# A change to a kernel

A Trainium2 kernel in raw Bass. Each change is traced through the code before it is run; then its result is given, and at the end why.

## The inputs

From the reference program:

~~~python
kernel_name = 'mk_vit_tower_cls_d1_tok_img768_r4_64a31e'
~~~

The reference program's inputs, by name, type and shape:

~~~text
x: float32 [4, 3, 512, 192]
cls_tok: float32 [1, 1, 192]
L0_tok_freq_bands: float32 [6]
L0_tok_W: float32 [192, 6912]
L0_attn_Wq: float32 [192, 64]
L0_attn_Wk: float32 [192, 64]
L0_attn_Wv: float32 [192, 192]
L0_attn_Wf: float32 [192, 64]
L0_attn_bf: float32 [64]
L0_attn_Wo: float32 [192, 192]
L0_attn_gamma: float32 [192]
L0_attn_beta: float32 [192]
L0_ffn_router_w: float32 [192, 8]
L0_ffn_w_gate: float32 [8, 192, 192]
L0_ffn_w_up: float32 [8, 192, 192]
L0_ffn_w_down: float32 [8, 192, 192]
L0_ffn_ws_gate: float32 [192, 768]
L0_ffn_ws_up: float32 [192, 768]
L0_ffn_ws_down: float32 [768, 192]
L0_ffn_sg_w: float32 [192, 1]
L0_ffn_sg_b: float32 [1]
~~~

## The kernel

This version passes the check below. Parts that the changes do not touch are left out, as marked.

~~~python
from contextlib import ExitStack
import numpy as np
import concourse.bass as bass
from concourse import mybir
F32 = mybir.dt.float32
F32R = mybir.dt.float32r
BF16 = mybir.dt.bfloat16
I32 = mybir.dt.int32
ALU = mybir.AluOpType
ACT = mybir.ActivationFunctionType
AX_X = mybir.AxisListType.X
P = 128
# ... lines 13 to 16 left out
DB = D - P
NF = 6
M = 64
NE = 8
HS = 768
NCS = HS // P
NT = T // P
J = C3 * D
JC = J // P
NG = 2 * JC + 1
SLOTS = 3
CLS = 2
NR = NE + 2
NTOK = B * T + CLS
NBLK = B * NT + 1
NQ = B * NCS
NQB = 20
NTILE = (2 * NTOK - NE) // P + NE
XD = D + DB
ROW = XD + 2
C_DEST, C_GATE = XD, XD + 1
GROUPS = (1, 2, 4, 5, 5, 5, 7, 5, 5)
NXS = 22
NYR = 4
EP = 4
SP_ = 2
LNS = 14
TOPS = 12
GSTEPS = 3
PSTEPS = 20
RSQRT_SEED = float(0x5F3759DF)
TWO_PI = float(np.float32(2.0 * np.pi))
HALF_PI = float(np.float32(0.5 * np.pi))
LN_EPS = 1e-5
DEN_EPS = 1e-6
MAX_ODDS = float(np.float32(1e6) - np.float32(1.0))
CLIP = 20.0
FAR = 1e30
TOK = ((0, 1), (2, 3))
DN0, RT, A0, A1, A2 = 3, 4, 5, 6, 7
XT, GU, HT, YB = (5, 6), (0, 1), 7, 2
# ... lines 58 to 64 stand in the diff
                     ("rank", NE), ("o_a", D), ("o_b", D), ("dest", 2 * NBLK), ("iota", NTILE)):
    PACK[name_] = (sum(n for _, n in PACK.values()), cols_)
PACKED = sum(n for _, n in PACK.values())
def build(nc, xT, wT, freqs, cls_tok, packed, wsa, wsb, wds, wea, web, wdea, wdeb, blank, slots, ydram, out):
    with ExitStack() as ctx:
        def sb(name, shape, dt=F32):
            return ctx.enter_context(nc.sbuf_tensor(name, shape, dt))
        def sem(name):
            return ctx.enter_context(nc.semaphore(name))
        with ExitStack() as first:
            w_tok = first.enter_context(nc.sbuf_tensor("w_tok", [P, NG, 2 * 3, D], F32))
            feat = first.enter_context(nc.sbuf_tensor("feat", [P, SLOTS, 6, T], F32))
            x = first.enter_context(nc.sbuf_tensor("x", [P, JC + 1, T], F32))
        e_hi, e_lo, e_b = (sb(n, [P, NE, 2 * D], F32R) for n in ("e_hi", "e_lo", "e_b"))
        sr = sb("sr", [P, 2, D])
        yr = sb("yr", [P, NYR, D])
        with ExitStack() as second:
            raw_a = second.enter_context(nc.sbuf_tensor("raw_a", [P, NE, 2 * D], F32))
            raw_b = second.enter_context(nc.sbuf_tensor("raw_b", [P, NE, 2 * D], F32))
        with ExitStack() as third:
            xs = third.enter_context(nc.sbuf_tensor("xs", [P, NXS, ROW], F32))
            wd_ea = third.enter_context(nc.sbuf_tensor("wd_ea", [P, NE, D], F32))
            wd_eb = third.enter_context(nc.sbuf_tensor("wd_eb", [P, NE, D], F32))
        yin = sb("yin", [P, 2, B, NT, D])
        pad = sb("pad", [P, SLOTS * 6 * T - 2 * B * NT * D])
        s_ring = sb("s_ring", [P, 2, T])
        hid_ring = sb("hid_ring", [P, 3, T])
        pack = sb("pack", [P, PACKED])
        def part(name, lo=0, hi=P):
            c0, n = PACK[name]
            return pack[lo:hi, c0:c0 + n]
        wqk_a, wff_a, wv_a, wo_a, gb_a = (part(n) for n in ("qk_a", "ff_a", "v_a", "o_a", "gb_a"))
        wqk_b, wff_b, wv_b, wo_b = (part(n, DB, P) for n in ("qk_b", "ff_b", "v_b", "o_b"))
        gb_b, neg_bf, sgb = part("gb_b", 0, DB), part("neg_bf"), part("sgb")
        ident, causal = part("ident"), part("causal")
        rank = part("rank")
        iota = part("iota", 0, 1)
        dest = part("dest").bitcast(I32).rearrange("p (c n) -> p c n", c=2)
        wr_raw = part("wr").rearrange("p (h n) -> p h n", h=2)
        wra_hi, wra_lo, wrb = (sb(n, [P, NR], F32R) for n in ("wra_hi", "wra_lo", "wrb"))
# ... lines 105 to 107 left out
        one = sb("one", [P, 1])
# ... lines 109 to 119 left out
        with nc.sbuf_tensor("r", [P, 7, T], F32) as r:
# ... lines 121 to 131 left out
        X23 = sb("X23", [P, 2, 4, T], F32R)
        h_c = sb("h_c", [CLS, 1, D])
        xn_c = sb("xn_c", [CLS, 1, D])
        xc = sb("xc", [P, 4, CLS], F32R)
        ht_cls = sb("ht_cls", [P, NCS * CLS])
        state = sb("state", [M, D + 1])
        s_c = sb("s_c", [P, 1])
        st, mv = sb("st", [P, NT, 6]), sb("mv", [P, NT, 2])
        ve, y, ya = sb("ve", [P, NT]), sb("y", [P, NT]), sb("ya", [P, NT])
        den, rden = sb("den", [P, NT]), sb("rden", [P, NT])
        lg, lg2 = sb("lg", [P, NT, NE + 1]), sb("lg2", [P, NT, NE])
        top = sb("top", [P, 4, NT])
        key = sb("key", [P, NT, NE])
        oh1, oh2 = sb("oh1", [P, NT + 1, NE]), sb("oh2", [P, NT + 1, NE])
        oh12 = sb("oh12", [P, NT + 1, NE], BF16)
        dz, ez, iz = sb("dz", [P, NT, 2]), sb("ez", [P, NT, 2]), sb("iz", [P, NT, 2])
        om, p2 = sb("om", [P, NT]), sb("p2", [P, NT])
        alpha = sb("alpha", [P, NBLK])
        rks = sb("rks", [P, NT + 2, NE])
        cnt, nbk, dold, nxt = sb("cnt", [P, NE]), sb("nbk", [P, NE]), sb("dold", [P, NE]), sb("nxt", [P, 1])
        aft, nba, new = sb("aft", [P, NE]), sb("nba", [P, NE]), sb("new", [P, NE])
        nbi = sb("nbi", [P, NE], I32)
        incl, excl, gap, dd = sb("incl", [P, NE]), sb("excl", [P, NE]), sb("gap", [P, NE]), sb("dd", [P, NE])
        th, base, grow = sb("th", [P, NE]), sb("base", [P, NE]), sb("grow", [P, NE])
        slot, past = sb("slot", [P, NT + 1, NE]), sb("past", [P, NT + 1, NE])
        sl1, sl2 = sb("sl1", [P, NT + 1, NE]), sb("sl2", [P, NT + 1, NE])
        posf = sb("posf", [P, NT + 1, 2])
        posi = sb("posi", [P, 2, NT + 1, 2], I32)
        em_z, em_r, em_w = sb("em_z", [1, NTILE, NE - 1]), sb("em_r", [1, NTILE]), sb("em_w", [1, NTILE])
        emap, emapi = sb("emap", [1, NTILE]), sb("emapi", [1, NTILE], I32)
        ps = ctx.enter_context(nc.psum_tensor("ps", [P, 8, 512], F32))
        R_E, R_PHI, R_S, R_P, R_C, R_QK, R_K = range(7)
        at = r[:, 0:4, :]
        xt_b = r[DB:P, R_K, :]
        names = """w_small f_in ws_in wds_in wde_in cls_in blank_in split_hi split_done router_split consts_ok
            n_ready r_raw r_ready sin_ready tok_group
            h_ready ln_step xn_ready xpose1 xta_ready xtb_ready qk_psum f_psum v01_psum v23_psum v_ready
            e_ready ee_ready odds_ready oddsc_ready s_ready scan_ready c_ready p_ready phi_ready
            qk_ready k_in at_psum at_diag at_rest state_psum state_ready av_psum den_ready rden_ready hh_ready hn_ready
            xpose2 nta_ready ntb_ready wo_psum h2_ready xn2_ready xpose3 xh_ready xl_ready
# ... lines 172 to 178 stand in the diff
        S = {n: sem(n) for n in names.split()}
        (w_small, f_in, ws_in, wds_in, wde_in, cls_in, blank_in, split_hi, split_done, router_split, consts_ok,
         n_ready, r_raw, r_ready, sin_ready, tok_group,
         h_ready, ln_step, xn_ready, xpose1, xta_ready, xtb_ready, qk_psum, f_psum, v01_psum, v23_psum, v_ready,
         e_ready, ee_ready, odds_ready, oddsc_ready, s_ready, scan_ready, c_ready, p_ready, phi_ready,
         qk_ready, k_in, at_psum, at_diag, at_rest, state_psum, state_ready, av_psum, den_ready, rden_ready, hh_ready, hn_ready,
         xpose2, nta_ready, ntb_ready, wo_psum, h2_ready, xn2_ready, xpose3, xh_ready, xl_ready,
# ... lines 186 to 192 stand in the diff
        wt_in = [sem(f"wt_in{k}") for k in range(NG)]
        xc_in = [sem(f"xc_in{k}") for k in range(JC + 1)]
        xs_in = [sem(f"xs_in{g}") for g in range(len(GROUPS))]
        yscat = [sem(f"yscat{i}") for i in range(NYR)]
        y_in = [sem(f"y_in{b}") for b in range(B)]
        def width(a):
            cls = a == 0
            return (CLS, CLS, 1) if cls else (T, P, NT)
        def residual(a):
            return h_c[:, :, :] if a == 0 else H[:, a - 1, :, :]
        def normed(a):
            return xn_c if a == 0 else xn
        def payload(a, copy=0):
            t = pay_b if copy else pay_a[1 if a == 0 else a % 2]
            return t[0:CLS, NT:NT + 1, :] if a == 0 else t[:, 0:NT, :]
        def operands(a):
            if a == 0:
                return [xc[:, i, :] for i in range(4)]
            return [(X01, X23)[(a - 1) // 2][:, (a - 1) % 2, i, :] for i in range(4)]
        def choice(a):
            TP = width(a)[1]
            lo, hi = (NT, NT + 1) if a == 0 else (0, NT)
            return oh1[0:TP, lo:hi, :], oh2[0:TP, lo:hi, :]
        def alphas(a):
            TP = width(a)[1]
            return alpha[0:TP, NBLK - 1:NBLK] if a == 0 else alpha[0:TP, (a - 1) * NT:a * NT]
        def ranked(a):
            return NT + 1 if a == 1 else NT
        def scattered(a):
            return 16 * 2 * (a * NT + 1)
        def rank_place(a):
            return (RT, P) if a <= 2 else (A2, 0)
        def logit_bank(a):
            return A0 if a == B else RT
        def score_place(j):
            return ((A2, 0), (A1, 0), (A0, 0), (A0, 2 * P))[j]
        def x_block(k):
            return k // 2 if k < 2 * JC else JC
        def x_parts(k):
            return 16 if k < 2 * JC else 32
# ... lines 233 to 243 left out
        def _(sp):
            def load_x(b, k):
                sem_ = xc_in[k]
                if k < JC:
                    sp.dma_start(x[:, k, :], xT[b, k * P:(k + 1) * P, :]).then_inc(sem_, 16)
                else:
                    for half in range(2):
                        sp.dma_start(x[half * DB:(half + 1) * DB, k, :], xT[b, JC * P:J, :]).then_inc(sem_, 16)
            def load_wt(k):
                if k < 2 * JC:
                    j0 = (k // 2) * P
                    src = wT[j0:j0 + P, :, :].rearrange("j (c q i) o -> j c q (i o)", c=2, q=2)[:, :, k % 2, :]
                    sp.dma_start(w_tok[:, k, :, :].rearrange("p (c i) o -> p c (i o)", c=2), src).then_inc(wt_in[k], 16)
                else:
                    for half in range(2):
                        src = wT[JC * P:J, :, :].rearrange("j (c f) o -> j c f o", f=2)[:, :, half, :]
                        sp.dma_start(w_tok[half * DB:(half + 1) * DB, k, :, :], src).then_inc(wt_in[k], 16)
            for half in range(2):
                sp.dma_start(f_col[half * DB:(half + 1) * DB, :],
                             freqs[half:half + 1, :].to_broadcast([DB, NF + 3])).then_inc(f_in, 16)
            load_x(0, 0)
            load_wt(0)
            sp.dma_start(h_c[:, 0, :], cls_tok[0:1, :].to_broadcast([CLS, D])).then_inc(cls_in, 16)
            load_wt(1)
            sp.dma_start(pack[:, :], packed).then_inc(w_small, 16)
            for k in range(2, NG):
                if k % 2 == 0:
                    load_x(0, x_block(k))
                load_wt(k)
            sp.dma_start(raw_sa[:, :], wsa).then_inc(ws_in, 16)
            sp.dma_start(raw_sb[:, :], wsb).then_inc(ws_in, 16)
            def next_x(a):
                for k in range(JC + 1):
                    sp.wait_ge(r_ready, NG * a + min(2 * k + 2, NG))
                    load_x(a + 1, k)
            next_x(0)
            sp.dma_start(slots, blank).then_inc(blank_in, 16)
            sp.dma_start(w_down[:, :, :].rearrange("p c d -> p (c d)"), wds).then_inc(wds_in, 16)
            next_x(1)
            next_x(2)
            sp.wait_ge(tok_group, NG * B)
            for p in range(EP):
                cut = slice(p * NE // EP, (p + 1) * NE // EP)
                cols = slice(cut.start * 2 * D, cut.stop * 2 * D)
                sp.dma_start(raw_a[:, cut, :].rearrange("p e n -> p (e n)"), wea[:, cols]).then_inc(eraw_in, 16)
                sp.dma_start(raw_b[:, cut, :].rearrange("p e n -> p (e n)"), web[:, cols]).then_inc(eraw_in, 16)
            sp.wait_ge(esplit_done, EP)
            sp.dma_start(wd_ea[:, :, :].rearrange("p e d -> p (e d)"), wdea).then_inc(wde_in, 16)
            sp.dma_start(wd_eb[:, :, :].rearrange("p e d -> p (e d)"), wdeb).then_inc(wde_in, 16)
            sp.wait_ge(scat, scattered(B))
            s = 0
            for g, n in enumerate(GROUPS):
                if s >= NXS:
                    last = s + n - 1 - NXS
                    for i in range(NYR):
                        sp.wait_ge(yscat[i], 16 * (last // NYR + 1))
                sp.dma_start(xs[:, s % NXS:s % NXS + n, :],
                             slots[s * P:(s + n) * P, :].rearrange("(s p) c -> p s c", p=P)).then_inc(xs_in[g], 16)
                s += n
            for i in range(NYR):
                sp.wait_ge(yscat[i], 16 * len(range(i, NTILE, NYR)))
            for b in range(B):
                for c in range(2):
                    lo = c * NTOK + b * T
                    sp.dma_start(yin[:, c, b, :, :],
                                 ydram[lo:lo + T, :].rearrange("(i p) d -> p i d", p=P)).then_inc(y_in[b], 16)
            for c in range(2):
                lo = c * NTOK + B * T
                sp.dma_start(y_cls[:, c, :], ydram[lo:lo + CLS, :]).then_inc(yc_in, 16)
            def store(b):
                sp.wait_ge(final_ready, b + 1)
                sp.dma_start(out[b, 1:T + 1, :].rearrange("(i p) d -> p i d", p=P), H[:, b, :, :]).then_inc(out_dma, 16)
            for b in range(B - 1):
                store(b)
            sp.wait_ge(finalc_ready, 1)
            for b in range(B):
                sp.dma_start(out[b, 0:1, :], h_c[0:1, 0, :]).then_inc(clsout_dma, 16)
            store(B - 1)
            sp.wait_ge(out_dma, 16 * B)
            sp.wait_ge(clsout_dma, 16 * B)
        @block.gpsimd
        def _(pool):
            def rounds(a, k):
                q = NG * a + k
                if not (q < SLOTS):
                    pool.wait_ge(tok_group, q - SLOTS + 1)
                if a == 0 and k == 0:
                    pool.wait_ge(f_in, 32)
                pool.wait_ge(xc_in[x_block(k)], x_parts(k) * (a + 1))
                for i in range(3):
                    fi = f_index(k, i)
                    ins = pool.tensor_scalar(feat[:, k % SLOTS, i, :].bitcast(I32), x[:, x_block(k), :],
                                             f_col[:, fi:fi + 1], 1.0, ALU.mult, ALU.mult)
                ins.then_inc(n_ready, 1)
            def second_payload(a):
                pool.wait_ge(xn2_ready, a + 1)
                if a >= 2:
                    pool.wait_ge(scat, scattered(a - 1))
                for a_ in ((0, 1) if a == 1 else (a,)):
                    TP, nt = width(a_)[1:]
                    b0 = NBLK - 1 if a_ == 0 else (a_ - 1) * NT
                    one_, two_ = payload(a_), payload(a_, 1)
                    pool.tensor_copy(two_[:, :, 0:XD], one_[:, :, 0:XD])
                    for c, p_ in enumerate((one_, two_)):
                        ins = pool.tensor_copy(p_[:, :, C_DEST].bitcast(I32), dest[0:TP, c, b0:b0 + nt])
                ins.then_inc(payb_ready, 1)
            def scatter(a, t):
                if t == 0:
                    pool.wait_ge(blank_in, 16)
                    pool.wait_ge(payb_ready, a)
                    pool.wait_ge(gates_ready, a + 1)
                    pool.wait_ge(slots_ready, a)
                TP = CLS if t == NT else P
                for c in range(2):
                    idx = posi[0:TP, a % 2, t, c:c + 1]
                    pool.indirect_dma_start(slots, bass.IndirectOffsetOnAxis(ap=idx, axis=0),
                                            (pay_a[a % 2], pay_b)[c][0:TP, t, :], None).then_inc(scat, 16)
            def y_scatter(s):
                pool.wait_ge(ry_ready, s + 1)
# ... lines 363 to 368 stand in the diff
                    if b >= 2:
                        if k == 1:
                            second_payload(b - 1)
                        for t in {6: (0,), 7: (1, 2), 8: (3, 4)}.get(k, ()):
                            if t < ranked(b - 1):
                                scatter(b - 1, t)
# ... lines 375 to 380 stand in the diff
            for s in range(NTILE):
                y_scatter(s)
        @block.scalar
        def _(act):
            def sines(a, k, halves=(0, 1)):
                q = NG * a + k
                if 0 in halves:
                    act.wait_ge(r_ready, q + 1)
                    act.activation(feat[:, k % SLOTS, 0:3, :], feat[:, k % SLOTS, 0:3, :], ACT.Sin,
                                   scale=TWO_PI).then_inc(sin_ready, 1)
                if 1 in halves:
                    act.activation(feat[:, k % SLOTS, 3:6, :], feat[:, k % SLOTS, 3:6, :], ACT.Sin,
                                   bias=half_pi[:, :], scale=-TWO_PI).then_inc(sin_ready, 1)
            def take_h(b):
                act.wait_ge(tok_group, NG * (b + 1))
                if b == 0:
                    act.wait_ge(split_done, SP_)
                for i in range(2):
                    ins = act.activation(H[:, b, 2 * i:2 * i + 2, :].rearrange("p a b -> p (a b)"),
                                         ps[:, TOK[b % 2][i], 0:2 * D], ACT.Copy)
                ins.then_inc(h_ready, 1)
            def attn1(a):
                W, TP, nt = width(a)
                act.wait_ge(xpose1, a + 1)
                act.activation(xt_a[:, 0:W], ps[:, A0, 0:W], ACT.Copy).then_inc(xta_ready, 1)
            def take_v(a, i):
                W, TP, nt = width(a)
                if i == 0:
                    act.wait_ge(v01_psum, a + 1)
                else:
                    act.wait_ge(v23_psum, a)
                n = min(2, nt)
                ins = act.activation(v[0:TP, 2 * i:2 * i + n, 0:D],
                                     ps[0:TP, (A1, A0)[i], 0:n * D].rearrange("p (t d) -> p t d", d=D), ACT.Copy)
                if nt == 1 or i == 1:
                    ins.then_inc(v_ready, 1)
            def odds(a):
                W, TP, nt = width(a)
                act.wait_ge(f_psum, a + 1)
                act.activation(r[:, R_S, 0:W], ps[:, A0, 0:W], ACT.Exp, bias=neg_bf[:, :],
# ... lines 421 to 477 left out
            def split_hi_piece(p):
                act.wait_ge(ws_in, 32)
                n = NCS * 2 * P // SP_
                cut, cols = slice(p * NCS // SP_, (p + 1) * NCS // SP_), slice(p * n, (p + 1) * n)
                act.activation(wa_hi[:, cut, :, :].rearrange("p c t n -> p (c t n)"), raw_sa[:, cols], ACT.Copy)
                act.activation(wb[:, cut, :, :].rearrange("p c t n -> p (c t n)"), raw_sb[:, cols],
                               ACT.Copy).then_inc(split_hi, 1)
            def expert_hi(p):
                act.wait_ge(eraw_in, 32 * EP)
                cut = slice(p * NE // EP, (p + 1) * NE // EP)
                act.activation(e_hi[:, cut, :].rearrange("p e n -> p (e n)"),
                               raw_a[:, cut, :].rearrange("p e n -> p (e n)"), ACT.Copy)
                act.activation(e_b[:, cut, :].rearrange("p e n -> p (e n)"),
                               raw_b[:, cut, :].rearrange("p e n -> p (e n)"), ACT.Copy).then_inc(esplit_hi, 1)
            def tile_high(s):
                act.wait_ge(rxt_psum, s + 1)
                if s >= 2:
                    act.wait_ge(rgu_psum, s - 1)
                act.activation(xhr[:, s % 2, :], ps[:, XT[s % 2], 0:2 * P], ACT.Copy).then_inc(rxh_ready, 1)
            def tile_silu(s):
                act.wait_ge(rgu_psum, s + 1)
                if s >= 2:
                    act.wait_ge(rhid_ready, s - 1)
                act.activation(sr[:, s % 2, :], ps[:, GU[s % 2], 0:D], ACT.Silu).then_inc(rsilu_ready, 1)
# ... lines 502 to 558 left out
            for q in range(NQB):
# ... lines 560 to 582 left out
                if q in Q_SPLIT:
                    expert_hi(Q_SPLIT.index(q))
# ... lines 585 to 597 left out
        def _(dve):
            def layernorm(src, dst, a, which, TP, nt, done, twice=False, parts=(0, 1, 2)):
# ... lines 600 to 621 left out
                if 2 in parts:
                    for i in range(nt):
                        ins = dve.tensor_scalar(dst[0:TP, i, 0:D], src[0:TP, i, 0:D], mv[0:TP, i, 0:1],
                                                y[0:TP, i:i + 1], ALU.subtract, ALU.mult)
                        if twice:
                            ins = dve.tensor_scalar(dst[0:TP, i, D:XD], src[0:TP, i, P:D], mv[0:TP, i, 0:1],
                                                    y[0:TP, i:i + 1], ALU.subtract, ALU.mult)
                    ins.then_inc(done, 1)
            def remainders(a, k):
# ... lines 631 to 633 left out
                for i in range(3):
                    fi = f_index(k, i)
                    ins = dve.scalar_tensor_tensor(feat[:, s, i, :], x[:, x_block(k), :], f_col[:, fi:fi + 1],
                                                   feat[:, s, i, :].bitcast(I32), ALU.mult, ALU.subtract)
# ... lines 638 to 648 left out
            def attn1(a):
                W, TP, nt = width(a)
                dve.wait_ge(xpose1, a + 1)
                dve.tensor_copy(xt_b[:, 0:W], ps[0:DB, A1, 0:W]).then_inc(xtb_ready, 1)
# ... lines 653 to 719 left out
            def attn6(a):
                W, TP, nt = width(a)
                dve.wait_ge(xpose2, a + 1)
                dve.tensor_scalar(xt_b[:, 0:W], ps[0:DB, A2, 0:W], gb_b[:, 0:1], gb_b[:, 1:2], ALU.mult,
# ... lines 724 to 741 left out
            def attn8(a):
# ... lines 743 to 745 left out
                dve.tensor_tensor(xl_a_, ps[:, A2, 0:W], xh_a_.bitcast(F32), ALU.subtract)
                dve.tensor_tensor(xl_b_, ps[:, A1, 0:W], xh_b_.bitcast(F32), ALU.subtract).then_inc(xl_ready, 1)
            def router(a):
# ... lines 749 to 771 left out
                dve.tensor_tensor(dz[0:TP, 0:nt, 0], top[0:TP, 2, 0:nt], top[0:TP, 0, 0:nt], ALU.subtract)
# ... lines 773 to 797 left out
            def places(a, parts=(0, 1, 2)):
# ... lines 799 to 807 left out
                if 0 in parts:
# ... lines 809 to 813 left out
                    next_(dve.tensor_tensor(new[:, :], nba[:, :], nbk[:, :], ALU.subtract))
                    next_(dve.tensor_tensor_scan(incl[:, :], one[:, 0:1].to_broadcast([P, NE]), new[:, :],
                                                 nxt[:, 0:1], ALU.mult, ALU.add))
                    next_(dve.tensor_tensor(excl[:, :], incl[:, :], new[:, :], ALU.subtract))
                    dve.scalar_tensor_tensor(th[:, :], nbk[:, :], float(P), cnt[:, :], ALU.mult, ALU.subtract)
                    dve.scalar_tensor_tensor(base[:, :], cnt[:, :], -1.0, dold[:, :], ALU.add, ALU.add)
                    next_(dve.tensor_tensor(gap[:, :], excl[:, :], nbk[:, :], ALU.subtract))
                    next_(dve.scalar_tensor_tensor(dd[:, :], gap[:, :], float(P), dold[:, :], ALU.mult, ALU.subtract))
# ... lines 822 to 828 left out
                    dve.tensor_reduce(posf[:, 0:n, 0], sl1[:, 0:n, :], AX_X, ALU.add)
                    next_(dve.tensor_reduce(posf[:, 0:n, 1], sl2[:, 0:n, :], AX_X, ALU.add))
                    if a >= 3:
                        dve.wait_ge(scat, scattered(a - 2))
                    ins = dve.tensor_copy(posi[:, a % 2, 0:n, :], posf[:, 0:n, :])
                    ins.then_inc(slots_ready, 1)
                    next_(dve.tensor_copy(cnt[:, :], aft[:, :]))
                if 2 in parts:
                    wide_t = iota.unsqueeze(2).to_broadcast([1, NTILE, NE - 1])
                    firsts = excl[0:1, 1:NE].unsqueeze(1).to_broadcast([1, NTILE, NE - 1])
                    dve.tensor_copy(nbk[:, :], nba[:, :])
                    dve.tensor_copy(nxt[:, :], incl[:, NE - 1:NE])
                    dve.tensor_scalar(em_w[:, :], iota, incl[0:1, NE - 1:NE], -float(NE - 1), ALU.is_ge, ALU.mult)
                    dve.tensor_tensor(em_z[:, :, :], wide_t, firsts, ALU.is_ge)
                    next_(dve.scalar_tensor_tensor(grow[:, :], new[:, :], 0.0, dd[:, :], ALU.is_gt, ALU.mult))
                    next_(dve.tensor_tensor(dold[:, :], dold[:, :], grow[:, :], ALU.add))
                    next_(dve.tensor_reduce(em_r[:, :], em_z[:, :, :], AX_X, ALU.add))
                    next_(dve.tensor_tensor(emap[:, :], emap[:, :], em_w[:, :], ALU.add))
                    next_(dve.tensor_tensor(emap[:, :], emap[:, :], em_r[:, :], ALU.add))
                    if a == B:
                        dve.tensor_copy(emapi[:, :], emap[:, :]).then_inc(emap_ready, 1)
            def hidden(q):
                dve.wait_ge(u_psum, q + 1)
                dve.wait_ge(silu_ready, q + 1)
                if q >= 3:
                    dve.wait_ge(down_ready, q - 2)
                dve.tensor_tensor(hid_ring[:, q % 3, :], s_ring[:, q % 2, :], ps[:, shared_bank(q, 1), :],
                                  ALU.mult).then_inc(hid_ready, 1)
            def finish(f):
                dve.wait_ge(down_ready, NCS * (f + 1))
                for t in range(NT):
                    h_ = H[:, f, t, :]
                    ins = dve.scalar_tensor_tensor(h_, ps[:, DN0 + t // 2, (t % 2) * D:(t % 2 + 1) * D],
                                                   alpha[:, f * NT + t:f * NT + t + 1], h_, ALU.mult, ALU.add)
                ins.then_inc(out_ready, 1)
            def split_piece(p):
                n = NCS * 2 * P // SP_
                cut, cols = slice(p * NCS // SP_, (p + 1) * NCS // SP_), slice(p * n, (p + 1) * n)
                dve.wait_ge(split_hi, p + 1)
                dve.tensor_tensor(wa_lo[:, cut, :, :].rearrange("p c t n -> p (c t n)"), raw_sa[:, cols],
# ... lines 869 to 883 stand in the diff
                    dve.wait_ge(rgu_psum, s - 1)
                dve.tensor_tensor(xlr[:, s % 2, :], ps[:, XT[s % 2], 0:2 * P], xhr[:, s % 2, :].bitcast(F32),
                                  ALU.subtract).then_inc(rxl_ready, 1)
            def tile_hidden(s):
                dve.wait_ge(rsilu_ready, s + 1)
                if s >= 2:
                    dve.wait_ge(rht_psum, s - 1)
                dve.tensor_tensor(hidt[:, s % 2, 0:D], sr[:, s % 2, :], ps[:, GU[s % 2], D:2 * D],
                                  ALU.mult).then_inc(rhid_ready, 1)
            def tile_out(s):
                dve.wait_ge(rdn_psum, s + 1)
                if s >= NYR:
                    dve.wait_ge(yscat[s % NYR], 16 * (s // NYR))
                dve.tensor_scalar(yr[:, s % NYR, :], ps[:, YB, 0:D], xs[:, s % NXS, C_GATE:C_GATE + 1], None,
                                  ALU.mult).then_inc(ry_ready, 1)
            def cls_hidden(n):
                dve.wait_ge(siluc_ready, n + 1)
                u = ps[0:CLS, CLS_UP[n], :].rearrange("p (j h m) -> p j h m", j=2, h=2)
                dve.tensor_tensor(hid_cls[:, n, :, :], s_cls[:, n, :, :], u[:, :, 1, :], ALU.mult).then_inc(hidc_ready, 1)
            def cls_hidden_t():
                dve.wait_ge(htc_psum, 1)
                dve.tensor_copy(ht_cls[:, :], ps[:, CLS_UP[0], 0:NCS * CLS]).then_inc(htc_ready, 1)
            def cls_shared():
                dve.wait_ge(downc_ready, 1)
                dve.scalar_tensor_tensor(h_c[:, 0, :], ps[0:CLS, CLS_UP[1], 0:D], alphas(0)[:, 0:1], h_c[:, 0, :],
                                         ALU.mult, ALU.add).then_inc(sharedc_ready, 1)
                dve.wait_ge(sharedc_ready, 1)
            def flat(t):
                return t.rearrange("p i d -> p (i d)")
            def combine(b):
                dve.wait_ge(y_in[b], 32)
                if b < B - 1:
                    dve.wait_ge(out_ready, b + 1)
                h_ = flat(H[:, b, :, :])
                dve.tensor_tensor(h_, h_, flat(yin[:, 0, b, :, :]), ALU.add).then_inc(done_step, 1)
                dve.wait_ge(done_step, b + 1)
                ins = dve.tensor_tensor(h_, h_, flat(yin[:, 1, b, :, :]), ALU.add)
                if b < B - 1:
                    ins.then_inc(final_ready, 1)
                else:
# ... lines 924 to 954 left out
            dve.tensor_tensor(wra_lo[:, :], wr_raw[:, 0, :], wra_hi[:, :].bitcast(F32), ALU.subtract)
            dve.tensor_tensor(wrb[DB:P, :], wr_raw[DB:P, 1, :], wrb[DB:P, :].bitcast(F32),
                              ALU.subtract).then_inc(router_split, 1)
# ... lines 958 to 1000 left out
                attn6(b)
                if b >= 2:
                    places(b - 1, [2])
                remainders(b, 8)
                attn7(b)
                if b + 1 < B:
                    remainders(b + 1, 0)
                attn8(b)
            attn0(B)
            router(B - 1)
            for q in range(NQB):
                hidden(q)
                if q == 0:
                    gates(B - 1)
                if q == Q_X1:
                    attn1(B)
                if q == Q_QKV:
                    negatives(B)
                    clip_odds(B)
                if q == Q_V23:
                    running_sum(B)
                    weigh_qk(B)
                if q == Q_RK3:
                    places(B - 1, [0, 1])
                if q == Q_SCORES:
                    attn3(B)
                    places(B - 1, [2])
                if q == Q_AV:
                    attn5(B)
                if q == Q_X2:
                    attn6(B)
                if q == Q_WO:
                    attn7(B)
                if q == Q_X3:
                    attn8(B)
                if q == Q_LG:
                    router(B)
                    gates(B)
                if q == Q_RK:
                    places(B, [0, 1])
# ... lines 1041 to 1048 stand in the diff
                    tile_low(i)
                if 1 <= i < NTILE + 1:
                    tile_hidden(i - 1)
                if i >= 3:
                    tile_out(i - 3)
            hidden(NQB)
            for n in range(3):
                cls_hidden(n)
            hidden(NQB + 1)
            cls_hidden_t()
            combine(0)
            hidden(NQB + 2)
            cls_shared()
            combine(1)
            hidden(NQB + 3)
            combine(2)
            cls_combine()
            combine(3)
            dve.wait_ge(down_ready, NQ)
            for t in range(NT):
                h_ = H[:, B - 1, t, :]
                ins = dve.scalar_tensor_tensor(h_, ps[:, DN0 + t // 2, (t % 2) * D:(t % 2 + 1) * D],
                                               alpha[:, (B - 1) * NT + t:(B - 1) * NT + t + 1], h_, ALU.mult, ALU.add)
            ins.then_inc(final_ready, 1)
        @block.tensor
        def _(pe):
            def project(a, k):
                q = NG * a + k
                if a == 0:
                    pe.wait_ge(wt_in[k], x_parts(k))
                elif a >= 2 and k == 0:
                    pe.wait_ge(h_ready, a - 1)
                for i in range(6):
                    if i % 3 == 0:
                        pe.wait_ge(sin_ready, 2 * q + 1 + i // 3)
                    for t in range(NT):
                        ins = pe.matmul(ps[:, TOK[a % 2][t // 2], (t % 2) * D:(t % 2 + 1) * D],
                                        feat[:, k % SLOTS, i, t * P:(t + 1) * P], w_tok[:, k, i, :],
                                        start=(k == 0 and i == 0 and t % 2 == 0), stop=(k == NG - 1 and i == 5),
                                        skip_group_check=True)
                ins.then_inc(tok_group, 1)
            def attn1(a):
# ... lines 1091 to 1095 left out
                for i in range(nt):
                    ins = pe.transpose(ps[0:DB, A1, i * P:i * P + TP], xn_[0:TP, i, P:D], ident[0:TP, 0:TP])
# ... lines 1098 to 1154 left out
            def attn6(a):
# ... lines 1156 to 1160 left out
                for i in range(nt):
                    ins = pe.transpose(ps[0:DB, A2, i * P:i * P + TP], xn_[0:TP, i, P:D], ident[0:TP, 0:TP])
# ... lines 1163 to 1185 left out
            def router(a):
# ... lines 1187 to 1192 left out
                for i in range(nt):
                    o, c = ps[0:TP, logit_bank(a), 16 * i:16 * i + NR], slice(i * P, i * P + TP)
# ... lines 1195 to 1223 left out
            def up_one(q, i):
# ... lines 1225 to 1228 left out
                if i == 1 and q >= 1:
                    pe.wait_ge(silu_ready, q)
                if q in (1, 2) and bank in TOK[1]:
                    pe.wait_ge(h_ready, B)
                if NQB <= q < NQB + 2:
                    if bank == YB:
                        pe.wait_ge(ry_ready, NTILE)
                    else:
                        pe.wait_ge(rhid_ready, NTILE - (NTILE - 1 - bank) % 2)
                xh_a_, xl_a_, xh_b_, xl_b_ = operands(f + 1)
                product(ps[:, bank, :], c, i, xh_a_, xl_a_, xh_b_, xl_b_).then_inc((g_psum, u_psum)[i], 1)
            def up(q):
                up_one(q, 0)
                up_one(q, 1)
            def down(q):
                f, c = q // NCS, q % NCS
                pe.wait_ge(hid_ready, q + 1)
                if q == 0:
                    pe.wait_ge(h_ready, B)
                    pe.wait_ge(dz_ready, B)
                    pe.wait_ge(wds_in, 16)
                if c == 0 and f >= 1:
                    pe.wait_ge(out_ready, f)
                for t in range(NT):
                    ins = pe.matmul(ps[:, DN0 + t // 2, (t % 2) * D:(t % 2 + 1) * D],
                                    hid_ring[:, q % 3, t * P:(t + 1) * P], w_down[:, c, :],
                                    start=(c == 0 and t % 2 == 0), stop=(c == NCS - 1), skip_group_check=True)
                ins.then_inc(down_ready, 1)
            def tile_x(s):
                if s == sum(GROUPS[0:group_of(s)]):
                    pe.wait_ge(xs_in[group_of(s)], 16)
                if s >= 2:
                    pe.wait_ge(rxl_ready, s - 1)
                pe.transpose(ps[:, XT[s % 2], 0:P], xs[:, s % NXS, 0:P], ident)
                pe.transpose(ps[:, XT[s % 2], P:2 * P], xs[:, s % NXS, P:XD], ident).then_inc(rxt_psum, 1)
            def tile_up(s, e):
                o = ps[:, GU[s % 2], 0:2 * D]
                def of(w):
                    return w[:, bass.ds(e, 1), :].rearrange("p e n -> p (e n)")
                pe.wait_ge(rxh_ready, s + 1)
                pe.wait_ge(rxl_ready, s + 1)
                if s == 0:
                    pe.wait_ge(esplit_done, EP)
                if s >= 2:
                    pe.wait_ge(rhid_ready, s - 1)
                xh, xl = xhr[:, s % 2, :], xlr[:, s % 2, :]
                pe.matmul(o, xh[:, 0:P], of(e_hi), start=True, stop=False)
                pe.matmul(o, xh[:, 0:P], of(e_lo), start=False, stop=False)
                pe.matmul(o, xl[:, 0:P], of(e_hi), start=False, stop=False)
                pe.matmul(o, xh[:, P:2 * P], of(e_b), start=False, stop=False)
                pe.matmul(o, xl[:, P:2 * P], of(e_b), start=False, stop=True).then_inc(rgu_psum, 1)
            def tile_hidden_t(s):
                pe.wait_ge(rhid_ready, s + 1)
                if s == 0:
                    pe.wait_ge(hidt_zero, 1)
                if s >= 1:
                    pe.wait_ge(rhtr_ready, s)
                pe.transpose(ps[:, HT, 0:P], hidt[:, s % 2, 0:P], ident)
                pe.transpose(ps[:, HT, P:2 * P], hidt[:, s % 2, P:2 * P], ident).then_inc(rht_psum, 1)
            def tile_down(s, e):
                pe.wait_ge(rhtr_ready, s + 1)
                if s >= 1:
                    pe.wait_ge(ry_ready, s)
                if s == 0:
                    pe.wait_ge(wde_in, 32)
                o = ps[:, YB, 0:D]
                pe.matmul(o, htr[:, s % 2, 0:P], wd_ea[:, bass.ds(e, 1), :].rearrange("p e n -> p (e n)"),
                          start=True, stop=False)
                pe.matmul(o, htr[:, s % 2, P:2 * P], wd_eb[:, bass.ds(e, 1), :].rearrange("p e n -> p (e n)"),
                          start=False, stop=True).then_inc(rdn_psum, 1)
            def cls_up():
                pe.wait_ge(rxl_ready, NTILE)
                pe.wait_ge(rhtr_ready, NTILE)
                xh_a_, xl_a_, xh_b_, xl_b_ = operands(0)
                for n in range(3):
                    o = ps[0:CLS, CLS_UP[n], :]
                    def of(w):
                        return w[:, 2 * n:2 * n + 2, :, :].rearrange("p c t n -> p (c t n)")
                    pe.matmul(o, xh_a_, of(wa_hi), start=True, stop=False)
                    pe.matmul(o, xh_a_, of(wa_lo), start=False, stop=False)
                    pe.matmul(o, xl_a_, of(wa_hi), start=False, stop=False)
                    pe.matmul(o, xh_b_, of(wb), start=False, stop=False)
                    pe.matmul(o, xl_b_, of(wb), start=False, stop=True).then_inc(gc_psum, 1)
            def cls_hidden_t():
                pe.wait_ge(hidc_ready, 3)
                for c in range(NCS):
# ... lines 1315 to 1419 left out
def kernel(x, cls_tok, L0_tok_freq_bands, L0_tok_W, L0_attn_Wq, L0_attn_Wk, L0_attn_Wv, L0_attn_Wf, L0_attn_bf,
# ... lines 1421 to 1433 left out
    for name, w in (("qk", qk), ("ff", ff), ("v", np.asarray(L0_attn_Wv)), ("o", np.asarray(L0_attn_Wo))):
        put(name + "_a", w[0:P])
        put(name + "_b", w[P:D], DB)
# ... lines 1437 to 1458 left out
    wde[:, 0], wde[0:DB, 1] = wd_[0:P], wd_[P:D]
# ... lines 1460 to 1485 left out
~~~

## The check

Each version is built for the chip and then run in the instruction-level simulator with its race detector on. The run must end, and the outputs must be finite and agree with the reference within bounds. A version can fail by a data race, a semaphore race, a deadlock, NaN or inf, wrong values, a read of memory that it has not written, or a refusal by the build. The simulator fills memory that was never written with NaN and refuses most reads of bytes that still belong to an earlier tile. The race detector takes semaphore waits and drains, with what follows from them, as order. Queue order serves between TensorE's matmuls and transposes, except in the row-tile case below; on another engine it does not order a compute instruction's write after an earlier compute instruction's read, whatever the distance. It also counts as data races, when nothing orders them, two engines on one PSUM bank and 32-partition quadrant, reads included; two matmuls from different row tiles of one tiling mode into one bank and quadrant; and two Pool instructions in which different Q7 cores both read or both write the same 16 partitions, the cores being counted from each operand's start partition. A wait on an engine's compute instruction covers its earlier compute instructions. Most reads of SBUF or PSUM bytes last written under another tensor's name are refused, padding included.

## Change 1, to the kernel above

~~~diff
--- before.py
+++ after.py
@@ -58,7 +58,7 @@
 CLS_UP = (5, 6, 7)
 AV_BANK, WO_BANK = (A2, A1), (A1, A0)
 Q_X1, Q_QKV, Q_V23, Q_RK3, Q_SCORES, Q_AV, Q_X2, Q_WO, Q_X3, Q_LG, Q_RK = 1, 2, 3, 4, 5, 6, 8, 9, 11, 12, 14
-Q_SPLIT = (7, 10, 13, 15)
+Q_SPLIT = (5, 7, 9, 11)
 PACK = {}
 for name_, cols_ in (("ident", P), ("causal", P), ("qk_a", 2 * M), ("qk_b", 2 * M), ("ff_a", 2 * M), ("ff_b", 2 * M),
                      ("v_a", D), ("v_b", D), ("neg_bf", 1), ("gb_a", 2), ("gb_b", 2), ("wr", 2 * NR), ("sgb", 1),
@@ -172,7 +172,7 @@
             lg_psum top_step dz_ready ez_ready gt_step gates_ready rank_psum rk_ready pos_step slots_ready emap_ready
             payb_ready scat
             g_psum u_psum silu_ready hid_ready down_ready out_ready
-            eraw_in esplit_hi esplit_done rxt_psum rxh_ready rxl_ready rgu_psum rsilu_ready rhid_ready
+            eraw_in esplit_hi esplit_lo esplit_done rxt_psum rxh_ready rxl_ready rgu_psum rsilu_ready rhid_ready
             rht_psum rhtr_ready rdn_psum ry_ready hidt_zero
             gc_psum siluc_ready hidc_ready htc_psum htc_ready downc_ready sharedc_ready
             yc_in done_step final_ready finalc_ready out_dma clsout_dma"""
@@ -186,7 +186,7 @@
          lg_psum, top_step, dz_ready, ez_ready, gt_step, gates_ready, rank_psum, rk_ready, pos_step, slots_ready, emap_ready,
          payb_ready, scat,
          g_psum, u_psum, silu_ready, hid_ready, down_ready, out_ready,
-         eraw_in, esplit_hi, esplit_done, rxt_psum, rxh_ready, rxl_ready, rgu_psum, rsilu_ready, rhid_ready,
+         eraw_in, esplit_hi, esplit_lo, esplit_done, rxt_psum, rxh_ready, rxl_ready, rgu_psum, rsilu_ready, rhid_ready,
          rht_psum, rhtr_ready, rdn_psum, ry_ready, hidt_zero,
          gc_psum, siluc_ready, hidc_ready, htc_psum, htc_ready, downc_ready, sharedc_ready,
          yc_in, done_step, final_ready, finalc_ready, out_dma, clsout_dma) = (S[n] for n in names.split())
@@ -363,6 +363,18 @@
                 idx = xs[:, s % NXS, C_DEST:C_DEST + 1].bitcast(I32)
                 pool.indirect_dma_start(ydram, bass.IndirectOffsetOnAxis(ap=idx, axis=0),
                                         yr[:, s % NYR, :], None).then_inc(yscat[s % NYR], 16)
+            def expert_lo(p):
+                cut = slice(p * NE // EP, (p + 1) * NE // EP)
+                pool.wait_ge(esplit_hi, p + 1)
+                pool.tensor_tensor(e_lo[:, cut, :].rearrange("p e n -> p (e n)"),
+                                  raw_a[:, cut, :].rearrange("p e n -> p (e n)"),
+                                  e_hi[:, cut, :].rearrange("p e n -> p (e n)").bitcast(F32),
+                                   ALU.subtract).then_inc(esplit_lo, 1)
+                pool.wait_ge(esplit_lo, p + 1)
+                low = e_b[DB:P, cut, :].rearrange("p e n -> p (e n)")
+                pool.tensor_tensor(low, raw_b[DB:P, cut, :].rearrange("p e n -> p (e n)"), low.bitcast(F32),
+                                  ALU.subtract).then_inc(esplit_done, 1)
+                pool.wait_ge(esplit_done, p + 1)
             for b in range(B):
                 for k in range(NG):
                     rounds(b, k)
@@ -375,6 +387,8 @@
             second_payload(B - 1)
             for t in range(ranked(B - 1)):
                 scatter(B - 1, t)
+            for p in range(EP):
+                expert_lo(p)
             second_payload(B)
             for t in range(ranked(B)):
                 scatter(B, t)
@@ -869,15 +883,6 @@
                                   wa_hi[:, cut, :, :].rearrange("p c t n -> p (c t n)").bitcast(F32), ALU.subtract)
                 low = wb[DB:P, cut, :, :].rearrange("p c t n -> p (c t n)")
                 dve.tensor_tensor(low, raw_sb[DB:P, cols], low.bitcast(F32), ALU.subtract).then_inc(split_done, 1)
-            def expert_lo(p):
-                cut = slice(p * NE // EP, (p + 1) * NE // EP)
-                dve.wait_ge(esplit_hi, p + 1)
-                dve.tensor_tensor(e_lo[:, cut, :].rearrange("p e n -> p (e n)"),
-                                  raw_a[:, cut, :].rearrange("p e n -> p (e n)"),
-                                  e_hi[:, cut, :].rearrange("p e n -> p (e n)").bitcast(F32), ALU.subtract)
-                low = e_b[DB:P, cut, :].rearrange("p e n -> p (e n)")
-                dve.tensor_tensor(low, raw_b[DB:P, cut, :].rearrange("p e n -> p (e n)"), low.bitcast(F32),
-                                  ALU.subtract).then_inc(esplit_done, 1)
             def tile_low(s):
                 dve.wait_ge(rxh_ready, s + 1)
                 if s >= 2:
@@ -1041,8 +1046,6 @@
                     places(B, [2])
                 if q >= 1 and q % NCS == 0:
                     finish(q // NCS - 1)
-                if q in Q_SPLIT:
-                    expert_lo(Q_SPLIT.index(q))
             dve.memset(hidt[:, :, D:2 * P], 0.0).then_inc(hidt_zero, 1)
             for i in range(NTILE + 3):
                 if i < NTILE:
~~~

### Trace

1. The hunks, in order.
- Hunk 1: `Q_SPLIT` goes from (7, 10, 13, 15) to (5, 7, 9, 11); it sets the trips of the ScalarE `q` loop that call `expert_hi`.
- Hunks 2 and 3: new semaphore `esplit_lo`, in the name string and the tuple.
- Hunk 4: `expert_lo` on Pool; reads `raw_a`, `raw_b`, `e_hi` and `e_b[DB:P]`, writes `e_lo` and `e_b[DB:P]`; waits on `esplit_hi`, `esplit_lo`, `esplit_done`.
- Hunk 5: four calls between `scatter(B - 1, t)` and `second_payload(B)`.
- Hunks 6 and 7: the VectorE `expert_lo` and its call go, with the wait `dve.wait_ge(esplit_hi, p + 1)`.

2. Constants. `e_b[DB:P]` against `ps[0:DB]` halves and `half * DB:(half + 1) * DB` filling 128 partitions give DB = 64, D = 192. `NQ = B * NCS` with `hidden(NQB + 3)` last gives 24 = B × 6, so B = 4. `cut` is 0:2, 2:4, 4:6, 6:8. The name sits between `esplit_hi` and `esplit_done` in both lists, so the unpacking matches. The semaphore count is about 115 names plus the lists, below the 256 on the core, of which some are reserved.

3. Counts on Pool. p = 0: wait `esplit_hi` ≥ 1, first subtract raises `esplit_lo` to 1, wait, second raises `esplit_done` to 1, wait. p = 3: 4, 4, 4. Each semaphore has one incrementing engine, and each increment is waited for before the next instruction. `sp.wait_ge(esplit_done, EP)` and the TensorE wait in `tile_up(0)` are met only by the fourth increment, which follows all eight subtracts. No ambiguous wait arises.

4. Who writes the bytes read? `raw_a`, `raw_b` come by DMA, 8 × 16 = 128 on `eraw_in`; `expert_hi` waits `32 * EP` = 128, writes `e_hi` and then `e_b`, and increments `esplit_hi` on the second. That wait covers the earlier activation, so Pool's inputs are written under their names and ordered. ScalarE's piece p + 1 touches other experts' columns than Pool's piece p.

5. Do the new writes collide with aliases? `e_hi`, `e_lo`, `e_b` are allocated after `first` closes and so lie over `w_tok`, `feat`, `x`. The chain is `sp.wait_ge(tok_group, NG * B)`, the raw DMAs, `eraw_in`, `esplit_hi`, Pool. The last matmul group follows every sine, remainder and round through `sin_ready`, `r_ready`, `n_ready`. The earlier trip 5 instead of 7 does not shorten this chain. `xs` and `wd_ea` overlay `raw_a`, `raw_b`; their loads follow `sp.wait_ge(esplit_done, EP)`, which covers Pool's reads directly and ScalarE's through `esplit_hi` ≥ 4.

6. Pool neighbours and Q7 cores. The first subtract covers partitions 0 to 127, core k on 16k onward. The second starts at partition 64, so core 0 counts as 64 to 79. They share no tensor, and `esplit_lo` and `esplit_done` waits sit between all of them anyway. Before the first subtract stand the copies of `second_payload(3)`, waited for in `scatter(3, 0)` by `pool.wait_ge(payb_ready, a)`, and DMAs. After the last stand the copies of `second_payload(4)`, behind `pool.wait_ge(esplit_done, 4)`. Within the second subtract all three operands start at 64, so the in-place read and write map to the same core. These close.

7. The removed wait. VectorE no longer learns of `esplit_hi`. Its later reads of the overlay region are `xs` in `tile_out`, behind `rdn_psum`, hence `xs_in` and SP's wait on `esplit_done`. `sr`, `yr` lie after `e_b`, over the freed `first` region; `sr` is written by ScalarE after its own `eraw_in` wait, `yr` behind `rdn_psum`. The memset of `hidt` follows the `q` loop; its allocation is left out. If it lies over `r`, its readers are attention steps independent of the split. No lost order shows in the printed lines.

8. Deadlock? Pool waits for `esplit_hi` ≥ 4, given at ScalarE trip q = 11, before `second_payload(4)`. Does ScalarE up to trip 11 need anything Pool issues later? Pool's later work is `second_payload(4)`, `scatter(4, t)` and `y_scatter`; these feed `payb_ready`, `scat`, `yscat`. The printed waiters are Pool, SP's `scattered(B)`, and `places`: `dve.wait_ge(scat, scattered(a - 2))`, for a = 3 `scattered(1)` = 160 and for a = 4 `scattered(2)` = 288, both issued before the new block. Pool's earlier `scatter(3, 0)` needs `slots_ready` ≥ 3 from VectorE at q = 4 and `gates_ready` from q = 0; neither depends on Pool's new block. `expert_hi(0)` at q = 5 needs `tok_group` = NG × 4, which needs nothing that Pool issues in or after its new block. The payload reuse wait in VectorE's `attn7(4)` is left out; `pay_a[0]` was last scattered for a = 2, also before the block. No cycle appears.

9. Legality of the operands. All are SBUF, so Pool's lack of a PSUM port does not matter. The inputs are F32 or bitcast to F32, and they start at equal partitions, which satisfies the check the Trainium skill, "VectorE: DVE Perf Modes", describes for `tensor_tensor`. The outputs are the new point: `e_lo` and `low` are `F32R` tensors, written without a bitcast. In the passing kernel every printed writer of an `F32R` tensor is a ScalarE activation or a VectorE op. The design depends on it: `e_hi` is the rounded copy and `e_lo` the remainder, so an `F32R` write is a rounding conversion by the engine. The Trainium skill, "DMA: Bandwidth & Descriptors", treats a float32r destination as a cast. Whether GpSimd may produce a float32r output the Trainium skill does not say. The Pool ops printed so far write F32 or I32 only, so nothing in the code shows the dtype accepted there. The question stays open.

10. Values, if the build accepts it. The arithmetic is the same fp32 subtract as before on the same operands. `e_lo` is raw minus rounded, and `e_b[64:128]` is replaced by its remainder once per piece, since each `cut` is visited once. Any difference in rounding the remainder is second order.

11. Weighing. No race, semaphore ambiguity, cycle or unwritten read follows from the printed lines. The riskiest new access is Pool's in-place update of `e_b[DB:P]` from partition 64, closed by `pool.wait_ge(esplit_hi, p + 1)` before it and `pool.wait_ge(esplit_done, p + 1)` after it. The remaining doubt is a refusal of the `F32R` output on Pool, which no printed line establishes. The forecast is a pass, with a build refusal as the next most likely result.

Verdict before the run: it passes the check (chance of passing: 66 in 100).

### Result

The version failed with a data race.

~~~text
RaceCondition: Serialization hazard (Pool instruction with Q7 core 4 reading SBUF partitions 64-79 then Pool instruction with Q7 core 0 reading SBUF partitions 64-79): the earlier instruction completes at semaphore $169 >= 416 and engine Pool has only waited for $169 >= 288 when the current instruction issues; two Q7 cores both reading, or both writing, the same 16 SBUF partitions at the same time can corrupt data and hang the Pool engine (seen on trn2 hardware). Make the Pool engine wait for the earlier instruction's completion before it issues the current one.
Earlier instruction:
I-458 :  PL DMACopy out=[dt.float32@slots_set:[[258, 4992], [1, 258]]] in=[dt.float32@pay_b_set+774:[[1290, 128], [1, 258]], dt.int32@posi_set+17:[[20, 128], [1, 1]], R[Pool_last_index_456]] queue=qPoolDynamic mode=Copy oob_is_err=True cce_op=AluOpType.bypass single_packet=False ant_dge_precooked=False  update:S[scat]+=16
Current instruction:
I-462 :  PL TensorTensor wait:S[esplit_lo]>=1 out=[dt.float32r@e_b_set+196608:[[3072, 64], [1, 768]]] in=[dt.float32@raw_b_set+196608:[[3072, 64], [1, 768]], dt.float32@e_b_set+196608:[[3072, 64], [1, 768]]] op=AluOpType.subtract  update:S[esplit_done]++1
~~~

## Trying a fix

The message pairs the last DMA of `scatter(B - 1, 3)`, which completes `scat` at 416, with the second subtract of `expert_lo(0)`. The message counts the DMA as core 4 reading 64-79; the subtract starts at `DB` = 64, so core 0 reads 64-79. `scattered(3)` = 16 × 2 × 13 = 416. Pool's latest wait is `scattered(2)` = 288, from `second_payload(3)`. The `esplit_lo` wait covers the first subtract, not completion of a DMA issued earlier. The hunk that adds four calls after that scatter set it off; step 6 named the DMAs and passed over them. Pool must wait for 416 before the first subtract from partition 64. One wait before the loop serves all four pieces; later scatters follow the waits on `esplit_done`.

~~~diff
--- before.py
+++ after.py
@@ -388,4 +388,5 @@
             for t in range(ranked(B - 1)):
                 scatter(B - 1, t)
+            pool.wait_ge(scat, scattered(B - 1))
             for p in range(EP):
                 expert_lo(p)
~~~

All 26 scatter DMAs issued so far raise `scat` to exactly 416, and later increments come after the new wait, so the count is unambiguous and reachable. All of those DMAs are issued before the new wait, so it can close no cycle. The compute copies before the loop are covered by `payb_ready`. What remains is a fault hidden behind the first, such as one from the wait that VectorE lost; the printed lines show none, so a pass is likely. Chance of passing: 88 in 100.

The patched version passed the check.

The run confirms that waiting for 416 orders the scatters before the subtracts from partition 64; the patched version was not run on a chip. The patch cures the fault and keeps both subtracts on Pool. It gives up any overlap of the last scatters with the first `e_lo` subtract, which starts at partition 0. The same wait just before the second subtract would spare that, a placement no run tested.

## Why change 1 failed

The rule comes from the check and the message: two Pool instructions in which different Q7 cores both read, or both write, the same 16 partitions need a wait or an explicit drain between them, whatever tensors they name, and an indirect DMA issued from Pool counts as one. In the kernel before the change the same scatters were issued, but the subtract that starts at partition 64 ran on VectorE, where Q7 cores play no part.

The message states corruption and hangs seen on trn2. Neither version was run on a chip.

The trace in hindsight. Step 6 went wrong. It noted "The second starts at partition 64, so core 0 counts as 64 to 79", then listed what precedes the block as copies "and DMAs" and closed. It tested the compute neighbours and left the Pool-issued DMAs untested against the Q7 rule. "They share no tensor" was beside the point: the rule goes by partitions.

Step 8 counted `scat` only for deadlock; its 160 and 288 are right. Its list of printed waiters left out `tile_out` and SP, which wait on `yscat`; both waits come after the split, so its finding of no cycle stands. Step 7 also left out a VectorE read of the overlay region: `combine` reads `yin`, which is allocated where `raw_a` and `raw_b` stood. Its wait on `y_in` follows SP's wait on `esplit_done`, so the lost wait does no harm there. Step 5 laid `e_hi`, `e_lo` and `e_b` over `w_tok`, `feat` and `x`; with `NG` = 9 the three fit inside `w_tok`, and its chain of waits still holds. Step 2 spoke of about 115 semaphore names; the string holds 104, and the total is still below the 256 on the core, of which some are reserved. Step 11's claim of no race was therefore false, and it named `esplit_hi` and `esplit_done` as closing an access that neither orders against the scatters. Step 9's doubt about `F32R` output on Pool was no fault: the build accepted it, and the patched version passed with the writes of `e_lo` and `e_b[DB:P]` still on Pool.

To carry over. When an instruction moves onto Pool, list the Pool instructions before and after it with no wait between that covers the earlier one, indirect DMAs included. Look for operands that start at different partitions, so that different cores both read or both write the same 16 partitions. For an earlier DMA, compare the semaphore value Pool has waited for with the value at which that DMA completes.
